# A change to a kernel

A Trainium2 kernel in raw Bass. Each change is traced through the code before it is run; then its result is given, and at the end why.

## The inputs

From the reference program:

~~~python
kernel_name = 'mk_gnn_resnorm_d1_gnn_r8_773186'
_drawn_inputs = setup_inputs
def setup_inputs(seed: int=0):
    np.random.seed(seed)
    _w = jnp.asarray
    def _rec_inputs():
        import jax
        import jax.numpy as jnp
        _gk = jax.random.key(seed)
        x = -0.000202 + 1 * jax.random.normal(jax.random.fold_in(_gk, 1), (6250, 128), jnp.float32)
        _s = jax.random.randint(jax.random.fold_in(_gk, 2), (50000,), 0, 6250, jnp.int32)
        _d = jax.random.randint(jax.random.fold_in(_gk, 3), (50000,), 0, 6250, jnp.int32)
        _loop = jnp.arange(6250, dtype=jnp.int32)
        src = jnp.concatenate([_s, _d, _loop])
        dst = jnp.concatenate([_d, _s, _loop])
        _o = jnp.argsort(dst, stable=True)
        src = src[_o]
        dst = dst[_o]
        edge_type_8 = jax.random.randint(jax.random.fold_in(_gk, 12), (106250,), 0, 8, jnp.int32)
        return (x, src, dst, edge_type_8)
    x, src, dst, edge_type_8 = _rec_inputs()
    def _L0_gnn_setup():
        import jax, jax.numpy as jnp
        import numpy as np
        N = 6250
        E = 200000
        D = 128
        R = 8
        L = 3
        def _rgcn_layer(x, src, dst, edge_type, W, W_root, b):
            n = x.shape[0]
            out = x @ W_root + b
            x_src = x[src]
            for r in range(R):
                mask = (edge_type == r).astype(x.dtype)
                agg = jax.ops.segment_sum(x_src * mask[:, None], dst, num_segments=n)
                cnt = jax.ops.segment_sum(mask, dst, num_segments=n)
                mean = agg / jnp.maximum(cnt, 1.0)[:, None]
                out = out + mean @ W[r]
            return out
        key = jax.random.key(seed)
        ks = jax.random.split(key, 6)
        x = jax.random.normal(ks[0], (N, D), dtype=jnp.float32)
        edge_index = jax.random.randint(ks[1], (2, E), 0, N)
        edge_type = jax.random.randint(ks[2], (E,), 0, R)
        scale = 1.0 / np.sqrt(D)
        Ws = jax.random.normal(ks[3], (L, R, D, D), dtype=jnp.float32) * scale
        W_roots = jax.random.normal(ks[4], (L, D, D), dtype=jnp.float32) * scale
        bs = jnp.zeros((L, D), dtype=jnp.float32)
        return {'x': x, 'edge_index': edge_index, 'edge_type': edge_type, 'Ws': Ws, 'W_roots': W_roots, 'bs': bs}
    _L0_gnn_all = _L0_gnn_setup()
    _L0_gnn_in = {k: v for k, v in _L0_gnn_all.items() if k in ('Ws', 'W_roots', 'bs')}
    del _L0_gnn_all
    return {'x': x, 'src': src, 'dst': dst, 'edge_type_8': edge_type_8, 'L0_gnn_Ws': _L0_gnn_in['Ws'], 'L0_gnn_W_roots': _L0_gnn_in['W_roots'], 'L0_gnn_bs': _L0_gnn_in['bs']}
def setup_inputs(seed=0):
    import zlib
    import numpy as np
    out = dict(_drawn_inputs(seed))
    spreads = {'L0_gnn_bs': (0.0, 0.1)}
    factors = {}
    for name, (base, spread) in spreads.items():
        noise = np.random.default_rng([zlib.crc32(name.encode()), seed]).standard_normal(out[name].shape)
        drawn = base * np.exp(spread * noise) if base else spread * noise
        out[name] = jnp.asarray(drawn.astype(out[name].dtype))
    for name, factor in factors.items():
        out[name] = (out[name] * factor).astype(out[name].dtype)
    return out
~~~

## The kernel

This version passes the check below. Parts that the changes do not touch are left out, as marked.

~~~python
from contextlib import ExitStack
import concourse.bass as bass
from concourse import mybir
F32 = mybir.dt.float32
BF16 = mybir.dt.bfloat16
I32 = mybir.dt.int32
ALU = mybir.AluOpType
ACT = mybir.ActivationFunctionType
AX = mybir.AxisListType
N = 6250
E = 106250
D = 128
R = 8
L = 3
P = 128
EPS = 1e-5
RAW = -(-E // (P * P))
FULL = E // (P * P)
TAIL = (E - FULL * P * P) // P
# ... lines 20 to 32 stand in the diff
BWIN = 32
CT = 8
PARTS = 3
NO_TYPE = 2000
BLK = 512
# ... lines 38 to 43 stand in the diff
def rgcn(nc, x, src, dst, typ, Ws, Wr, bs, out, table):
    with ExitStack() as ctx:
        def sb(name, shape, dt):
            return ctx.enter_context(nc.sbuf_tensor(name, shape, dt))
        def sem(name):
            return ctx.enter_context(nc.semaphore(name))
        def pair(name):
            return [sem(f"{name}{i}") for i in range(2)]
        ident = sb("ident", [P, P], F32)
# ... lines 53 to 55 left out
        iota_bf = sb("iota_bf", [P, P, CT], BF16)
        ones = sb("ones", [1, P], F32)
        eps = sb("eps", [P, 1], F32)
# ... lines 59 to 75 stand in the diff
        over_f = key[0:1, :]
        reach_f = weight[0:1, 0:NT]
        first_f = sb("first_f", [1, NI], F32)
        count_k = sb("count_k", [1, NI + 1], I32)
        base_0 = sb("base_0", [1, NT + AHEAD * GT], I32)
        base_k = sb("base_k", [1, NT + AHEAD * GT], I32)
        bucket_0 = sb("bucket_0", [1, NT + AHEAD * GT], I32)
# ... lines 83 to 97 stand in the diff
        inv_parts = sb("inv_parts", [P, BPAD, PARTS], BF16)
        with ExitStack() as early:
            def sb_early(name, shape, dt):
                return early.enter_context(nc.sbuf_tensor(name, shape, dt))
            iota_i = sb_early("iota_i", [P, P], I32)
            raw_src = sb_early("raw_src", [P, RAW, P], I32)
            raw_dst = sb_early("raw_dst", [P, RAW, P], I32)
            raw_typ = sb_early("raw_typ", [P, RAW, P], I32)
            bkt_i = sb_early("bkt_i", [P, RAW, P], I32)
# ... lines 107 to 114 stand in the diff
        w_root = sb("w_root", [D, D], F32)
        bias = sb("bias", [D, 1], F32)
        stats = sb("stats", [P, NS, 6], F32)
        moments = sb("moments", [P, NB * TB, 2], F32)
        std = sb("std", [P, NB * TB], F32)
        rstd = sb("rstd", [P, NB * TB], F32)
        shift = sb("shift", [P, NB * TB], F32)
        ps_a = [ctx.enter_context(nc.psum_tensor(f"ps_a{i}", [P, BLK], F32)) for i in range(2)]
        ps_o = [ctx.enter_context(nc.psum_tensor(f"ps_o{i}", [P, BLK], F32)) for i in range(2)]
        ps_r = [ctx.enter_context(nc.psum_tensor(f"ps_r{i}", [P, BLK], F32)) for i in range(2)]
        ps_c = ps_a
        ps_w = [ctx.enter_context(nc.psum_tensor(f"ps_w{i}", [P, BLK], F32)) for i in range(2)]
# ... lines 127 to 134 left out
        const_ready = sem("const_ready")
        raw_cleared = sem("raw_cleared")
        dve_step = sem("dve_step")
        act_step = sem("act_step")
# ... lines 139 to 142 left out
        index_ready = sem("index_ready")
# ... lines 144 to 151 left out
        cell_full = pair("cell_full")
        cell_free = pair("cell_free")
        turned_full = pair("turned_full")
        turned_free = pair("turned_free")
        windows_full = sem("windows_full")
        weights_full = pair("weights_full")
        weights_free = pair("weights_free")
        weights_step = sem("weights_step")
        h_ready = sem("h_ready")
        w_ready = sem("w_ready")
        w_used = sem("w_used")
        root_added = sem("root_added")
# ... lines 164 to 175 stand in the diff
        o_full = pair("o_full")
        o_free = pair("o_free")
        r_full_act = pair("r_full_act")
        r_full_dve = pair("r_full_dve")
        r_free = pair("r_free")
# ... lines 181 to 188 left out
        def take(eng, credit):
            eng.wait_ge(credit, 1)
            eng.sem_inc(credit, -1)
        def load_value(eng, ap, lo, hi, why):
            _, v = nc.values_load_multi_w_load_instructions(
                ap, engines=[eng.engine], min_val=lo, max_val=hi, skip_runtime_bounds_check_because=why)
# ... lines 195 to 197 left out
        def load_bases(eng, start, n):
            return load_value(eng, base_k[0:1, bass.ds(start, n)], 0, N, "the chip clamps them to N")
        def load_buckets(eng, start, n):
            return load_value(eng, bucket_k[0:1, bass.ds(start, n)], 0, BUCKETS,
                              "the chip clamps them to the number of buckets")
        def block_cols(n):
            return min(BLK, N - n * BLK)
        def tile_rows(n):
# ... lines 206 to 211 stand in the diff
            cut = FULL * P * P
            sp.wait_ge(raw_cleared, 3)
            for raw, flat, landed in ((raw_dst, dst, dst_in), (raw_typ, typ, typ_in), (raw_src, src, src_in)):
# ... lines 215 to 230 left out
            sp.dma_start(x_rows[0:NTAIL, NS - 1, :], x[whole:N, :]).then_inc(x_in, 16)
# ... lines 232 to 241 left out
            with sp.Fori(1, L) as layer:
                take(sp, w_used)
                load_weights(layer, layer * 48 + 48)
                for n in range(NB):
                    take(sp, rows_full[n % 2])
                    lo, cols = n * BLK, block_cols(n)
                    if cols == BLK:
                        sp.dma_start(table[lo:lo + BLK, :].rearrange("(t p) d -> p t d", p=P),
                                     rows[:, n * TB:(n + 1) * TB, :]).then_inc(table_in, 16)
                    else:
                        sp.dma_start(table[lo:N, :], rows[0:cols, n * TB, :]).then_inc(table_in, 16)
                sp.wait_ge(table_in, layer * (16 * NB))
# ... lines 254 to 257 left out
            sp.dma_start(x_again[0:NTAIL, NS - 1, :], x[whole:N, :]).then_inc(x_in, 16)
            for n in range(NB):
                take(sp, out_full)
                lo, cols = n * BLK, block_cols(n)
                if cols == BLK:
                    sp.dma_start(out[lo:lo + BLK, :].rearrange("(t p) d -> p t d", p=P),
                                 rows[:, n * TB:(n + 1) * TB, :]).then_inc(out_in, 16)
                else:
                    sp.dma_start(out[lo:N, :], rows[0:cols, n * TB, :]).then_inc(out_in, 16)
            sp.wait_ge(out_in, 16 * NB)
        @block.gpsimd
        def _(pool):
# ... lines 270 to 272 left out
            nc.gpsimd.memset(ident[:, :], 0.0).then_inc(const_step, 1)
            nc.gpsimd.memset(eps[:, :], EPS).then_inc(const_ready, 1)
            nc.gpsimd.iota(iota_i[:, :], pattern=[[1, P]], base=0, channel_multiplier=0).then_inc(const_ready, 1)
            pool.wait_ge(const_step, 1)
# ... lines 277 to 291 stand in the diff
                gather_pass(x)
            with pool.Fori(1, L):
                take(pool, table_ready)
                with pool.Fori(0, count_of):
                    gather_pass(table)
        @block.vector
        def _(dve):
            def done(ins):
                ins.then_inc(dve_step, 1)
                dve.wait_ge(dve_step, 1)
                dve.sem_inc(dve_step, -1)
            dve.wait_ge(dst_in, 16 * (4 + NT - FULL * P - TAIL - 1))
            nc.vector.tensor_scalar(bkt_i[:, :, :], raw_dst[:, :, :], WIN.bit_length() - 1, None,
# ... lines 305 to 321 left out
            dve.wait_ge(const_ready, 3)
# ... lines 323 to 333 left out
            for row in (base_f, span_f):
                for b in range(2):
                    lo, hi = b * BLK, min((b + 1) * BLK, RAW * P)
                    take(dve, r_full_dve[b])
                    done(nc.vector.tensor_copy(row[0:1, lo:hi], ps_r[b][0:1, 0:hi - lo]))
                    dve.sem_inc(r_free[b], 1)
# ... lines 340 to 364 left out
            def cells(start, q):
                b = q % 2
                take(dve, cell_free[b])
                nc.vector.tensor_tensor(
                    oh_cell[:, b, :, :],
                    cell_t[:, bass.ds(start + q * GT, GT)].unsqueeze(1).broadcast_to([P, P, GT]),
                    iota_bf[:, :, 0:GT], ALU.is_equal).then_inc(cell_full[b], 1)
            def count_cells(unit, g):
                take(dve, count_cell_free[g % 2])
                nc.vector.tensor_tensor(
                    count_cell[:, g % 2, :, :],
                    cell_t[:, bass.ds(unit * CH + g * CT, CT)].unsqueeze(1).broadcast_to([P, P, CT]),
                    iota_bf[:, :, :], ALU.is_equal).then_inc(count_cell_full[g % 2], 1)
            def add_counts(entry, h):
                start = load_value(dve, count_k[0:1, bass.ds(entry, 1)], 0, BUCKETS,
                                   "the chip clamps them to the number of buckets")[0]
                here = inverse[:, bass.ds(start, BWIN)]
                done(nc.vector.tensor_tensor(here, here, ps_c[h][:, 0:BWIN], ALU.add))
                dve.sem_inc(count_free[h], 1)
            take(dve, bkt_rows_ready)
            for b in range(2):
                lo, hi = b * BLK, min((b + 1) * BLK, NT)
# ... lines 387 to 392 stand in the diff
                    for h in range(2):
                        unit = two * 2 + h
                        nc.vector.tensor_tensor(
                            count_bkt[:, h, :, :].rearrange("p w (g t) -> p w g t", t=CT),
                            crel_bf[:, bass.ds(unit * CH, CH)].rearrange("p (g t) -> p g t", t=CT)
                            .unsqueeze(1).broadcast_to([P, BWIN, CH // CT, CT]),
                            iota_bf[:, 0:BWIN, :].unsqueeze(2).broadcast_to([P, BWIN, CH // CT, CT]),
                            ALU.is_equal)\
                            .then_inc(bkt_full[h], 1)
                        for g in range(CH // CT):
# ... lines 403 to 406 left out
                add_counts(NI, 1)
                nc.vector.tensor_scalar(count_k[:, :], count_k[:, :], float(BWIN), float(BUCKETS),
                                        ALU.add, ALU.min)
                done(nc.vector.tensor_scalar(crel_k[:, :], crel_k[:, :], float(BWIN), None, ALU.subtract))
            done(nc.vector.tensor_scalar(inverse[:, :], inverse[:, :], 1.0, None, ALU.max))
            done(nc.vector.reciprocal(inverse[:, :], inverse[:, :]))
            done(nc.vector.tensor_copy(inv_parts[:, :, 0], inverse[:, :]))
# ... lines 414 to 451 stand in the diff
                done(nc.vector.scalar_tensor_tensor(key[:, :], rel_k[:, :], float(WIN), key[:, :],
                                                    ALU.is_lt, ALU.mult))
            def weigh(first, q, t):
                b, col = q % 2, first + (q * GT + t)
                ins = nc.vector.tensor_scalar(
                    onehot[:, b, t, :], iota_1[:, :], key[:, bass.ds(col, 1)],
                    weight[:, bass.ds(col, 1)], ALU.is_equal, ALU.mult)
                if t + 1 == GT:
# ... lines 460 to 550 stand in the diff
                ins.then_inc(stats_in, 1)
            def take_moments(n):
                dve.wait_ge(stats_in, n + 1)
                for s in blocks_of(n):
                    part = tile_rows(s)
                    ins = nc.vector.bn_aggr(moments[0:part, s, :], stats[0:part, s, :])
                ins.then_inc(var_ready, 1)
            def invert(n):
                dve.wait_ge(std_ready, n + 1)
                part, lo, hi = tile_rows(n * TB), n * TB, n * TB + len(blocks_of(n))
                nc.vector.reciprocal(rstd[0:part, lo:hi], std[0:part, lo:hi]).then_inc(rstd_ready, 1)
                dve.wait_ge(rstd_ready, n + 1)
                nc.vector.scalar_tensor_tensor(shift[0:part, lo:hi], moments[0:part, lo:hi, 0], -1.0,
# ... lines 564 to 566 left out
            for n in range(NB + 3):
                if n < NB:
                    add_residual(n)
                if 0 <= n - 1 < NB:
                    take_stats(n - 1)
                if 0 <= n - 2 < NB:
# ... lines 573 to 575 left out
        @block.scalar
        def _(act):
            def done(ins):
# ... lines 579 to 586 stand in the diff
                    take(act, r_full_act[b])
                    done(nc.scalar.copy(to[:, lo:hi], ps_r[b][:, 0:hi - lo]))
                    act.sem_inc(r_free[b], 1)
            to_columns(brel_t)
# ... lines 591 to 608 stand in the diff
            done(nc.scalar.activation(out_t[:, N:NPAD], ident[:, 0:WIN], ACT.Copy, scale=0.0))
            def turned(q):
                b = q % 2
# ... lines 612 to 631 stand in the diff
                    take(act, r_full_act[b])
                    done(nc.scalar.activation(out_t[:, n * BLK:n * BLK + cols], ps_r[b][:, 0:cols],
                                              ACT.Identity, bias=bias[:, 0:1]))
                    act.sem_inc(r_free[b], 1)
                if last:
                    act.sem_inc(h_free, 1)
# ... lines 638 to 665 stand in the diff
                    part, lo, hi = tile_rows(n * TB), n * TB, n * TB + len(blocks_of(n))
                    act.wait_ge(var_ready, n + 1)
                    nc.scalar.activation(std[0:part, lo:hi], moments[0:part, lo:hi, 1], ACT.Sqrt,
                                         bias=eps[0:part, 0:1]).then_inc(std_ready, 1)
                if n > 0:
                    act.wait_ge(shift_ready, n)
                    for s in blocks_of(n - 1):
                        part = tile_rows(s)
                        ins = nc.scalar.activation(rows[0:part, s, :], rows[0:part, s, :], ACT.Identity,
                                                   bias=shift[0:part, s:s + 1], scale=rstd[0:part, s:s + 1])
                    ins.then_inc(out_full, 1)
        @block.tensor
        def _(pe):
            for b in range(2):
                pe.sem_inc(r_free[b], 1)
# ... lines 681 to 687 left out
            pe.wait_ge(const_ready, 3)
            take(pe, low_ready)
            for cols in (low, high):
                for b in range(2):
                    take(pe, r_free[b])
                    for n in range(b * TB, min((b + 1) * TB, RAW)):
                        ins = nc.tensor.matmul(ps_r[b][0:1, (n - b * TB) * P:(n - b * TB + 1) * P],
                                               cols[:, n:n + 1], ident[:, :], start=True, stop=True)
                    ins.then_inc(r_full_dve[b], 1)
            def to_columns(raw):
                for b in range(2):
                    take(pe, r_free[b])
                    for n in range(b * TB, min((b + 1) * TB, RAW)):
                        ins = nc.tensor.transpose(ps_r[b][:, (n - b * TB) * P:(n - b * TB + 1) * P],
                                                  raw[:, n, :], ident[:, :])
                    ins.then_inc(r_full_act[b], 1)
            take(pe, bkt_ready)
            to_columns(f_bkt)
            to_columns(f_cell)
            take(pe, src_ready)
            to_columns(f_src)
            take(pe, rel_ready)
            to_columns(f_dst)
            to_columns(f_typ)
            take(pe, reach_ready)
            for b in range(2):
                lo, hi = b * BLK, min((b + 1) * BLK, NT)
# ... lines 715 to 729 stand in the diff
            with pe.Fori(0, counts_of):
                take(pe, count_free[1])
                nc.tensor.matmul(ps_c[1][:, 0:BWIN], zeros[:, :], zeros[:, 0:BWIN], start=True, stop=True)\
                    .then_inc(count_cell_free[1], 1)
                with pe.Fori(0, NI // 2):
                    for h in range(2):
                        take(pe, bkt_full[h])
                        take(pe, count_free[h])
                        for g in range(CH // CT):
                            take(pe, count_cell_full[g % 2])
                            for t in range(CT):
                                tile = g * CT + t
                                ins = nc.tensor.matmul(ps_c[h][:, 0:BWIN], count_cell[:, g % 2, :, t],
                                                       count_bkt[:, h, :, tile],
                                                       start=(tile == 0), stop=(tile == CH - 1))
                            ins.then_inc(count_cell_free[g % 2], 1)
# ... lines 746 to 769 stand in the diff
            pe.reg_mov(done_of, 0)
# ... lines 771 to 780 stand in the diff
                b = u % 2
                take(pe, sums_full[b])
                take(pe, o_free[b])
                for r in range(R):
                    ins = nc.tensor.matmul(ps_o[b][:, 0:PAIR * WIN], w_rel[:, r, :],
                                           sums[:, b, r, :, :].rearrange("p t w -> p (t w)"),
                                           start=(r == 0), stop=(r == R - 1))
# ... lines 788 to 846 stand in the diff
    import concourse.bacc as _bacc
    from concourse import mybir as _mybir
# ... lines 849 to 855 left out
    out = nc.dram_tensor("out_rows", (N, D), F32, kind="ExternalOutput").ap()
    table = nc.dram_tensor("node_table", (N, D), F32, kind="Internal").ap()
# ... lines 858 to 860 left out
~~~

## The check

Each version is built for the chip and then run in the instruction-level simulator with its race detector on. The run must end, and the outputs must be finite and agree with the reference within bounds. A version can fail by a data race, a semaphore race, a deadlock, NaN or inf, wrong values, a read of memory that it has not written, or a refusal by the build. The simulator fills memory that was never written with NaN and refuses most reads of bytes that still belong to an earlier tile.

## Change 1, to the kernel above

~~~diff
--- before.py
+++ after.py
@@ -20,13 +20,15 @@
 REST = E - FULL * P * P - TAIL * P
 CH = 32
 GT = 4
-G = CH // GT
-LOOK = 4
-AHEAD = 3 * LOOK
+G = 26
+LOOKS = [0, 4, 8, 13, 17, 21, 26]
+AHEAD = G // 2
 PAIR = 2 * GT
 NI = -(-E // (P * CH))
 assert NI % 2 == 0
 NT = NI * CH
+assert NT % (G * GT) == 0
+NL = NT // (G * GT)
 WIN = 16
 KEYS = R * WIN
 BUCKETS = -(-N // WIN)
@@ -38,6 +40,7 @@
 NB = -(-N // BLK)
 NS = -(-N // P)
 TB = BLK // P
+BANKS = 6
 NTAIL = N - (NS - 1) * P
 NPAD = N + WIN
 BPAD = BUCKETS + BWIN
@@ -59,17 +62,17 @@
         low = sb("low", [P, RAW], F32)
         high = sb("high", [P, RAW], F32)
         low_bkt = sb("low_bkt", [P, RAW], F32)
-        src_t = sb("src_t", [P, RAW * P], I32)
+        src_t = sb("src_t", [P, max(RAW * P, NT + G * GT)], I32)
         rel_t = sb("rel_t", [P, RAW * P], F32)
         typ_t = sb("typ_t", [P, RAW * P], F32)
         cell_t = sb("cell_t", [P, RAW * P], BF16)
         brel_t = sb("brel_t", [P, RAW * P], F32)
         rel_k = sb("rel_k", [P, NT], F32)
         brel_k = sb("brel_k", [P, NT + AHEAD * GT], F32)
-        crel_k = rel_k
         crel_bf = sb("crel_bf", [P, NT], BF16)
         key = sb("key", [P, NT], F32)
         weight = sb("weight", [P, NT + AHEAD * GT], F32)
+        crel_k = weight[:, 0:NT]
         base_f = sb("base_f", [1, RAW * P], F32)
         span_f = sb("span_f", [1, RAW * P], F32)
         bucket_f = brel_k[0:1, 0:NT]
@@ -83,15 +86,15 @@
         bucket_k = sb("bucket_k", [1, NT + AHEAD * GT], I32)
         span_i = sb("span_i", [1, 5], I32)
         passes = sb("passes", [1, 2], I32)
-        idx = sb("idx", [P, 2, G, GT], I32)
-        ring = sb("ring", [P, 2, G, GT, D], F32)
+        idx = sb("idx", [P, G, GT], I32)
+        ring = sb("ring", [P, G, GT, D], F32)
         onehot = sb("onehot", [P, 2, GT, KEYS], F32)
         oh_cell = sb("oh_cell", [P, 2, P, GT], BF16)
         count_cell = sb("count_cell", [P, 2, P, CT], BF16)
         count_bkt = sb("count_bkt", [P, 2, BWIN, CH], BF16)
         oh_cell_t = sb("oh_cell_t", [P, 2, GT * P], BF16)
-        oh_bkt = sb("oh_bkt", [P, LOOK * GT, 2], BF16)
-        picked = sb("picked", [P, LOOK * GT, 2, PARTS], F32)
+        oh_bkt = sb("oh_bkt", [P, G * GT, 2], BF16)
+        picked = sb("picked", [P, G * GT, 2, PARTS], F32)
         sums = sb("sums", [D, 2, R, PAIR, WIN], F32)
         inverse = sb("inverse", [P, BPAD], F32)
         inv_rest = sb("inv_rest", [P, BPAD], F32)
@@ -107,8 +110,10 @@
             node_i = raw_dst
         h_t = sb("h_t", [D, NB * BLK], F32)
         out_t = sb("out_t", [D, NS * P], F32)
-        rows = sb("rows", [P, NB * TB, D], F32)
-        f_src, f_dst, f_typ, f_bkt, f_cell = (rows[:, n * RAW:(n + 1) * RAW, :] for n in range(5))
+        slots = ring[:, :, :, :].rearrange("p g t d -> p (g t) d")
+        rows = slots[:, 0:NB * TB, :]
+        f_src, f_dst, f_typ, f_bkt, f_cell = (
+            slots[:, G * GT - (n + 1) * RAW:G * GT - n * RAW, :] for n in range(5))
         x_rows = out_t[:, :].rearrange("p (t d) -> p t d", d=D)
         x_again = h_t[:, 0:NS * P].rearrange("p (t d) -> p t d", d=D)
         w_rel = sb("w_rel", [D, R, D], F32)
@@ -164,12 +169,14 @@
         sums_ready = [sem(f"sums_ready_{e}") for e in ("pe", "act")]
         rows_full = pair("rows_full")
         table_ready = sem("table_ready")
-        idx_full = [[sem(f"idx_full{h}_{q}") for q in range(G)] for h in range(2)]
-        gathered = [[sem(f"gathered{h}_{q}") for q in range(G)] for h in range(2)]
+        idx_full = [sem(f"idx_full{q}") for q in range(G)]
+        gathered = [sem(f"gathered{q}") for q in range(G)]
+        block_full = [sem(f"block_full{i}") for i in range(BANKS)]
+        block_free = [sem(f"block_free{i}") for i in range(BANKS)]
         oh_full = pair("oh_full")
         oh_free = pair("oh_free")
         a_full = pair("a_full")
-        a_free = pair("a_free")
+        a_free = sem("a_free")
         sums_full = pair("sums_full")
         sums_free = pair("sums_free")
         added = sem("added")
@@ -206,6 +213,7 @@
             return min(P, N - n * P)
         def blocks_of(n):
             return range(n * TB, min((n + 1) * TB, NS))
+        banks = ps_r + ps_a + ps_o
         block = ctx.enter_context(nc.Block())
         @block.sync
         def _(sp):
@@ -277,15 +285,14 @@
             nc.gpsimd.affine_select(out=ident[:, :], in_=ident[:, :], compare_op=ALU.not_equal, fill=1.0,
                                     base=0, pattern=[[-1, P]], channel_multiplier=1).then_inc(const_ready, 1)
             def gather_pass(source):
-                with pool.Fori(0, NI // 2):
-                    for h in range(2):
-                        for q in range(G):
-                            take(pool, idx_full[h][q])
-                            for t in range(GT):
-                                nc.gpsimd.indirect_dma_start(
-                                    out=ring[:, h, q, t, :], out_offset=None, in_=source,
-                                    in_offset=bass.IndirectOffsetOnAxis(ap=idx[:, h, q, t:t + 1], axis=0))\
-                                  .then_inc(gathered[h][q], 16)
+                with pool.Fori(0, NL):
+                    for q in range(G):
+                        take(pool, idx_full[q])
+                        for t in range(GT):
+                            nc.gpsimd.indirect_dma_start(
+                                out=ring[:, q, t, :], out_offset=None, in_=source,
+                                in_offset=bass.IndirectOffsetOnAxis(ap=idx[:, q, t:t + 1], axis=0))\
+                              .then_inc(gathered[q], 16)
             take(pool, passes_ready[2])
             count_of = load_passes(pool)
             with pool.Fori(0, count_of):
@@ -387,6 +394,20 @@
                 take(dve, r_full_dve[b])
                 done(nc.vector.tensor_tensor(crel_k[:, lo:hi], brel_t[:, lo:hi], ps_r[b][:, 0:hi - lo], ALU.add))
                 dve.sem_inc(r_free[b], 1)
+            for n in range(0, NB, 2):
+                take(dve, block_full[n % BANKS])
+                cols = block_cols(n)
+                done(nc.vector.tensor_copy(h_t[:, n * BLK:n * BLK + cols], banks[n % BANKS][:, 0:cols]))
+                dve.sem_inc(block_free[n % BANKS], 1)
+            dve.sem_inc(h_ready, 1)
+            take(dve, index_ready)
+            done(nc.vector.tensor_copy(src_t[:, NT:NT + G * GT], src_t[:, 0:G * GT]))
+            def first_windows():
+                nc.vector.tensor_copy(base_k[:, :], base_0[:, :])
+                nc.vector.tensor_copy(bucket_k[:, :], bucket_0[:, :])
+                nc.vector.tensor_copy(brel_k[:, :], brel_t[:, 0:NT + AHEAD * GT])
+                done(nc.vector.tensor_copy(rel_k[:, :], rel_t[:, 0:NT]))
+            first_windows()
             with dve.Fori(0, counts_of):
                 done(nc.vector.tensor_copy(crel_bf[:, :], crel_k[:, :]))
                 with dve.Fori(0, NI // 2) as two:
@@ -414,38 +435,31 @@
             done(nc.vector.tensor_tensor(inv_rest[:, :], inverse[:, :], inv_parts[:, :, 0], ALU.subtract))
             done(nc.vector.tensor_copy(inv_parts[:, :, 1], inv_rest[:, :]))
             done(nc.vector.tensor_tensor(inv_parts[:, :, 2], inv_rest[:, :], inv_parts[:, :, 1], ALU.subtract))
-            take(dve, index_ready)
-            done(nc.vector.tensor_copy(src_t[:, NT:NT + 2 * CH], src_t[:, 0:2 * CH]))
-            def first_windows():
-                nc.vector.tensor_copy(base_k[:, :], base_0[:, :])
-                nc.vector.tensor_copy(bucket_k[:, :], bucket_0[:, :])
-                nc.vector.tensor_copy(brel_k[:, :], brel_t[:, 0:NT + AHEAD * GT])
-                done(nc.vector.tensor_copy(rel_k[:, :], rel_t[:, 0:NT]))
             def next_windows():
                 nc.vector.tensor_scalar(base_k[:, :], base_k[:, :], float(WIN), float(N), ALU.add, ALU.min)
                 nc.vector.tensor_scalar(bucket_k[:, :], bucket_k[:, :], 1.0, float(BUCKETS), ALU.add, ALU.min)
                 nc.vector.tensor_scalar(brel_k[:, :], brel_k[:, :], 1.0, None, ALU.subtract)
                 done(nc.vector.tensor_scalar(rel_k[:, :], rel_k[:, :], float(WIN), None, ALU.subtract))
-            def which_bucket(start):
+            def which_bucket(start, tiles):
                 nc.vector.tensor_tensor(
-                    oh_bkt[:, :, :],
-                    brel_k[:, bass.ds(start, LOOK * GT)].unsqueeze(2).broadcast_to([P, LOOK * GT, 2]),
-                    iota_bf[:, 0:2, 0].unsqueeze(1).broadcast_to([P, LOOK * GT, 2]), ALU.is_equal)\
+                    oh_bkt[:, 0:tiles, :],
+                    brel_k[:, bass.ds(start, tiles)].unsqueeze(2).broadcast_to([P, tiles, 2]),
+                    iota_bf[:, 0:2, 0].unsqueeze(1).broadcast_to([P, tiles, 2]), ALU.is_equal)\
                     .then_inc(weights_step, 1)
-            def pick(r):
+            def pick(r, tiles):
                 take(dve, weights_full[r])
                 take(dve, weights_step)
                 nc.vector.tensor_tensor(
-                    picked[:, :, :, :],
-                    ps_w[r][:, 0:LOOK * GT * 2 * PARTS].rearrange("p (c w k) -> p c w k", w=2, k=PARTS),
-                    oh_bkt[:, :, :].unsqueeze(3).broadcast_to([P, LOOK * GT, 2, PARTS]), ALU.mult)\
+                    picked[:, 0:tiles, :, :],
+                    ps_w[r][:, 0:tiles * 2 * PARTS].rearrange("p (c w k) -> p c w k", w=2, k=PARTS),
+                    oh_bkt[:, 0:tiles, :].unsqueeze(3).broadcast_to([P, tiles, 2, PARTS]), ALU.mult)\
                     .then_inc(weights_step, 1)
-            def add_parts(start, r):
+            def add_parts(start, r, tiles):
                 take(dve, weights_step)
                 dve.sem_inc(weights_free[r], 1)
-                nc.vector.tensor_reduce(weight[:, bass.ds(start, LOOK * GT)],
-                                        picked[:, :, :, :].rearrange("p c w k -> p c (w k)"), AX.X, ALU.add)\
-                    .then_inc(weights_step, 1)
+                nc.vector.tensor_reduce(weight[:, bass.ds(start, tiles)],
+                                        picked[:, 0:tiles, :, :].rearrange("p c w k -> p c (w k)"),
+                                        AX.X, ALU.add).then_inc(weights_step, 1)
             def keys():
                 done(nc.vector.tensor_tensor(key[:, :], typ_t[:, 0:NT], rel_k[:, :], ALU.add))
                 done(nc.vector.scalar_tensor_tensor(key[:, :], rel_k[:, :], 0.0, key[:, :], ALU.is_ge, ALU.mult))
@@ -460,91 +474,96 @@
                     ins.then_inc(oh_full[b], 1)
             def refill(first, q):
                 take(dve, oh_free[q % 2])
-                nc.vector.tensor_copy(idx[:, q // G, q % G, :],
-                                      src_t[:, bass.ds(first + (2 * CH + q * GT), GT)])\
-                  .then_inc(idx_full[q // G][q % G], 1)
+                nc.vector.tensor_copy(idx[:, q, :], src_t[:, bass.ds(first + (G + q) * GT, GT)])\
+                  .then_inc(idx_full[q], 1)
             def add_out(start, q, t):
                 b, at = q // 2 % 2, (q % 2 * GT + t) * WIN
                 here = out_t[:, bass.ds(start[t], WIN)]
                 take(dve, added)
                 nc.vector.tensor_tensor(here, here, ps_o[b][:, at:at + WIN], ALU.add).then_inc(added, 1)
             def slot(first, q):
-                looks = q % LOOK == 0 and q < 2 * G
-                at, r = first + (q + AHEAD - 2 * LOOK) * GT, q // LOOK % 2
-                if q < 2 * G:
+                looks = q in LOOKS[:-1]
+                if looks:
+                    u = LOOKS.index(q) - 2
+                    r, lo = u % 2, LOOKS[u % (len(LOOKS) - 1)]
+                    tiles = (LOOKS[u % (len(LOOKS) - 1) + 1] - lo) * GT
+                    at = first + ((lo if u >= 0 else lo - G) + AHEAD) * GT
+                if q < G:
                     refill(first, q)
                     cells(first + AHEAD * GT, q)
                 if looks:
-                    which_bucket(at)
+                    which_bucket(at, tiles)
                 if q >= 2:
                     start = load_bases(dve, first + (q - 2) * GT, GT)
                     if q % 2 == 0:
                         take(dve, o_full[(q - 2) // 2 % 2])
                         dve.sem_inc(sums_free[(q - 2) // 2 % 2], 1)
                 for t in range(GT):
-                    if q + 2 < 2 * G:
+                    if q + 2 < G:
                         weigh(first, q + 2, t)
                     if q >= 2:
                         add_out(start, q - 2, t)
                     if looks and t == 0:
-                        pick(r)
+                        pick(r, tiles)
                     if looks and t == 2:
-                        add_parts(at, r)
+                        add_parts(at, r, tiles)
                 if looks:
                     take(dve, weights_step)
                 if q >= 2 and q % 2 == 1:
                     dve.wait_ge(added, 1)
                     dve.sem_inc(o_free[(q - 2) // 2 % 2], 1)
             def layer_sums():
-                first_windows()
                 with dve.Fori(0, count_of):
                     dve.sem_inc(windows_full, 1)
                     keys()
+                    first_looked = (LOOKS[4] - LOOKS[3]) * GT
                     for q in range(AHEAD):
-                        cells(0, q)
-                        if q == LOOK:
-                            which_bucket(0)
-                            pick(1)
-                            add_parts(0, 1)
+                        cells(-GT, q + 1)
+                        if q == LOOKS[4] - LOOKS[3]:
+                            which_bucket(0, first_looked)
+                            pick(1, first_looked)
+                            add_parts(0, 1, first_looked)
                             take(dve, weights_step)
                     take(dve, root_added)
-                    with dve.Fori(0, NI // 2) as two:
-                        first = two * (2 * CH)
+                    with dve.Fori(0, NL) as it:
+                        first = it * (G * GT)
                         for q in range(2):
                             for t in range(GT):
                                 weigh(first, q, t)
-                        for q in range(2 * G + 2):
+                        for q in range(G + 2):
                             slot(first, q)
+                    dve.wait_ge(added, 1)
+                    for s in sums_ready:
+                        dve.sem_inc(s, 1)
                     for r in range(2):
                         take(dve, weights_full[r])
                         dve.sem_inc(weights_free[r], 1)
                     take(dve, windows_free)
                     next_windows()
-                dve.wait_ge(added, 1)
-                for s in sums_ready:
-                    dve.sem_inc(s, 1)
             dve.sem_inc(added, 1)
             with dve.Fori(0, L - 1):
                 layer_sums()
                 for n in range(0, NB, 2):
-                    take(dve, r_full_dve[0])
+                    take(dve, block_full[n % BANKS])
                     part, tiles = tile_rows(n * TB), len(blocks_of(n))
                     done(nc.vector.tensor_scalar(
                         rows[0:part, n * TB:n * TB + tiles, :],
-                        ps_r[0][0:part, 0:tiles * D].rearrange("p (t d) -> p t d", d=D), 0.0, None, ALU.max))
-                    dve.sem_inc(r_free[0], 1)
+                        banks[n % BANKS][0:part, 0:tiles * D].rearrange("p (t d) -> p t d", d=D),
+                        0.0, None, ALU.max))
                     dve.sem_inc(rows_full[0], 1)
+                    dve.sem_inc(block_free[n % BANKS], 1)
+                first_windows()
             layer_sums()
             def add_residual(n):
-                b, part, tiles = n % 2, tile_rows(n * TB), len(blocks_of(n))
-                take(dve, r_full_dve[b])
+                b, part, tiles = n % BANKS, tile_rows(n * TB), len(blocks_of(n))
+                take(dve, block_full[b])
                 nc.vector.tensor_tensor(
                     rows[0:part, n * TB:n * TB + tiles, :], x_again[0:part, n * TB:n * TB + tiles, :],
-                    ps_r[b][0:part, 0:tiles * D].rearrange("p (t d) -> p t d", d=D), ALU.add)\
+                    banks[b][0:part, 0:tiles * D].rearrange("p (t d) -> p t d", d=D), ALU.add)\
                     .then_inc(residual_in, 1)
             def take_stats(n):
                 dve.wait_ge(residual_in, n + 1)
-                dve.sem_inc(r_free[n % 2], 1)
+                dve.sem_inc(block_free[n % BANKS], 1)
                 for s in blocks_of(n):
                     part = tile_rows(s)
                     ins = nc.vector.bn_stats(stats[0:part, s, :], rows[0:part, s, :])
@@ -579,8 +598,9 @@
                 ins.then_inc(act_step, 1)
                 act.wait_ge(act_step, 1)
                 act.sem_inc(act_step, -1)
-            for b in range(2):
-                act.sem_inc(a_free[b], 1)
+            act.sem_inc(a_free, 1)
+            act.wait_ge(const_ready, 3)
+            nc.scalar.activation(std[:, 0:1], eps[:, :], ACT.Sqrt)
             def to_columns(to):
                 for b in range(2):
                     lo, hi = b * BLK, min((b + 1) * BLK, RAW * P)
@@ -591,18 +611,19 @@
             to_columns(cell_t)
             act.sem_inc(bkt_rows_ready, 1)
             to_columns(src_t)
-            for h in range(2):
-                for q in range(G):
-                    at = h * CH + q * GT
-                    nc.scalar.copy(idx[:, h, q, :], src_t[:, at:at + GT]).then_inc(idx_full[h][q], 1)
+            early = G - -(-5 * RAW // GT)
+            for q in range(early):
+                nc.scalar.copy(idx[:, q, :], src_t[:, q * GT:(q + 1) * GT]).then_inc(idx_full[q], 1)
             to_columns(rel_t)
             to_columns(typ_t)
             act.sem_inc(index_ready, 1)
-            for n in range(NB):
-                b, cols = n % 2, block_cols(n)
-                take(act, r_full_act[b])
-                done(nc.scalar.copy(h_t[:, n * BLK:n * BLK + cols], ps_r[b][:, 0:cols]))
-                act.sem_inc(r_free[b], 1)
+            for q in range(early, G):
+                nc.scalar.copy(idx[:, q, :], src_t[:, q * GT:(q + 1) * GT]).then_inc(idx_full[q], 1)
+            for n in range(1, NB, 2):
+                take(act, block_full[n % BANKS])
+                cols = block_cols(n)
+                done(nc.scalar.copy(h_t[:, n * BLK:n * BLK + cols], banks[n % BANKS][:, 0:cols]))
+                act.sem_inc(block_free[n % BANKS], 1)
             act.sem_inc(h_ready, 1)
             take(act, passes_ready[1])
             count_of = load_passes(act)
@@ -612,20 +633,16 @@
                 take(act, r_full_act[b])
                 act.sem_inc(cell_free[b], 1)
                 take(act, turned_free[b])
-                done(nc.scalar.copy(oh_cell_t[:, b, :], ps_r[b][:, :]))
-                act.sem_inc(r_free[b], 1)
-                act.sem_inc(turned_full[b], 1)
+                nc.scalar.copy(oh_cell_t[:, b, :], ps_r[b][:, :]).then_inc(turned_full[b], 1)
             def evacuate(q):
                 a, b, at = q % 2, q // 2 % 2, q % 2 * GT
                 take(act, a_full[a])
                 act.sem_inc(oh_free[a], 1)
                 if q % 2 == 0:
                     take(act, sums_free[b])
-                done(nc.scalar.copy(sums[:, b, :, at:at + GT, :].rearrange("p r t w -> p t r w"),
-                                    ps_a[a][:, :].rearrange("p (t r w) -> p t r w", r=R, t=GT)))
-                act.sem_inc(a_free[a], 1)
-                if q % 2 == 1:
-                    act.sem_inc(sums_full[b], 1)
+                nc.scalar.copy(sums[:, b, :, at:at + GT, :].rearrange("p r t w -> p t r w"),
+                               ps_a[a][:, :].rearrange("p (t r w) -> p t r w", r=R, t=GT))\
+                  .then_inc(a_free if q % 2 == 0 else sums_full[b], 1)
             def root_and_sums(last=False):
                 for n in range(NB):
                     b, cols = n % 2, block_cols(n)
@@ -638,28 +655,28 @@
                 with act.Fori(0, count_of):
                     act.sem_inc(root_added, 1)
                     for q in range(AHEAD):
-                        turned(q)
-                    with act.Fori(0, NI // 2):
+                        turned(q + 1)
+                    with act.Fori(0, NL):
                         evacuate(0)
-                        for q in range(2 * G):
-                            if q + 1 < 2 * G:
+                        for q in range(G):
+                            if q + 1 < G:
                                 evacuate(q + 1)
                             if q >= 1:
                                 turned(q - 1)
-                        turned(2 * G - 1)
+                        turned(G - 1)
+                    take(act, sums_ready[1])
             with act.Fori(0, L - 1):
                 root_and_sums()
-                take(act, sums_ready[1])
                 for n in range(1, NB, 2):
-                    take(act, r_full_act[1])
+                    take(act, block_full[n % BANKS])
                     part, tiles = tile_rows(n * TB), len(blocks_of(n))
                     done(nc.scalar.activation(
                         rows[0:part, n * TB:n * TB + tiles, :],
-                        ps_r[1][0:part, 0:tiles * D].rearrange("p (t d) -> p t d", d=D), ACT.Relu))
-                    act.sem_inc(r_free[1], 1)
+                        banks[n % BANKS][0:part, 0:tiles * D].rearrange("p (t d) -> p t d", d=D), ACT.Relu))
                     act.sem_inc(rows_full[1], 1)
+                    act.sem_inc(block_free[n % BANKS], 1)
                 done(nc.scalar.activation(h_t[:, 0:N], out_t[:, 0:N], ACT.Relu))
-                act.sem_inc(h_ready, 1)
+                act.sem_inc(h_ready, 2)
             root_and_sums(last=True)
             for n in range(NB + 1):
                 if n < NB:
@@ -715,15 +732,29 @@
                 take(pe, r_free[b])
                 nc.tensor.matmul(ps_r[b][:, 0:hi - lo], ones[:, :], over_f[:, lo:hi], start=True, stop=True)\
                     .then_inc(r_full_dve[b], 1)
+            def take_r():
+                for b in range(2):
+                    take(pe, r_free[b])
+            def give_r():
+                for b in range(2):
+                    pe.sem_inc(r_free[b], 1)
+            def send_blocks(transpose):
+                for n in range(NB):
+                    if n >= BANKS:
+                        take(pe, block_free[n % BANKS])
+                    for s in blocks_of(n):
+                        ins = transpose(banks[n % BANKS], s, (s - n * TB) * P, tile_rows(s))
+                    ins.then_inc(block_full[n % BANKS], 1)
+                for i in range(BANKS):
+                    take(pe, block_free[i])
+            def to_features(bank, s, at, part):
+                return nc.tensor.transpose(bank[:, at:at + part], x_rows[0:part, s, :], ident[0:part, 0:part])
+            def to_rows(bank, s, at, part):
+                return nc.tensor.transpose(bank[0:part, at:at + D], out_t[:, s * P:s * P + part], ident[:, :])
             pe.wait_ge(x_in, 32)
-            for n in range(NB):
-                b = n % 2
-                take(pe, r_free[b])
-                for s in blocks_of(n):
-                    part, at = tile_rows(s), (s - n * TB) * P
-                    ins = nc.tensor.transpose(ps_r[b][:, at:at + part], x_rows[0:part, s, :],
-                                              ident[0:part, 0:part])
-                ins.then_inc(r_full_act[b], 1)
+            take_r()
+            send_blocks(to_features)
+            give_r()
             take(pe, passes_ready[0])
             count_of = load_passes(pe)
             counts_of = load_value(pe, passes[0:1, 1:2], 1, BUCKETS, "buckets over a window's")[0]
@@ -746,24 +777,25 @@
             def turn(q):
                 b = q % 2
                 take(pe, cell_full[b])
-                take(pe, r_free[b])
                 for t in range(GT):
                     ins = nc.tensor.matmul(ps_r[b][:, t * P:(t + 1) * P], oh_cell[:, b, :, t], ident_bf[:, :],
                                            start=True, stop=True)
                 ins.then_inc(r_full_act[b], 1)
-            def look_up(start, q, odd):
-                b, r = q % 2, (q // LOOK + odd) % 2
+            def look_up(start, q):
+                b = (q + G) % 2
+                u = max(i for i, lo in enumerate(LOOKS) if lo <= q % G)
+                r = u % 2
                 bucket = load_buckets(pe, start + q * GT, GT)
-                if q % LOOK == 0:
+                if q % G == LOOKS[u]:
                     take(pe, weights_free[r])
                 take(pe, turned_full[b])
                 for t in range(GT):
-                    at = (q % LOOK * GT + t) * 2 * PARTS
+                    at = ((q % G - LOOKS[u]) * GT + t) * 2 * PARTS
                     ins = nc.tensor.matmul(ps_w[r][:, at:at + 2 * PARTS], oh_cell_t[:, b, t * P:(t + 1) * P],
                                            inv_parts[:, bass.ds(bucket[t], 2), :].rearrange("p w k -> p (w k)"),
                                            start=True, stop=True)
                 ins.then_inc(turned_free[b], 1)
-                if q % LOOK == LOOK - 1:
+                if q % G + 1 == LOOKS[u + 1]:
                     nc.tensor.matmul(ps_w[r][:, BLK - 1:BLK], zeros[:, :], zeros[:, 0:1], start=True, stop=True)\
                         .then_inc(weights_full[r], 1)
             done_of = pe.alloc_register("gathers_done")
@@ -771,10 +803,11 @@
             def sum_edges(q, target):
                 b = q % 2
                 take(pe, oh_full[b])
-                take(pe, a_free[b])
-                pe.wait_ge(gathered[q // G][q % G], target)
+                if b == 0:
+                    take(pe, a_free)
+                pe.wait_ge(gathered[q], target)
                 for t in range(GT):
-                    ins = nc.tensor.matmul(ps_a[b][:, t * KEYS:(t + 1) * KEYS], ring[:, q // G, q % G, t, :],
+                    ins = nc.tensor.matmul(ps_a[b][:, t * KEYS:(t + 1) * KEYS], ring[:, q, t, :],
                                            onehot[:, b, t, :], start=True, stop=True)
                 ins.then_inc(a_full[b], 1)
             def apply_types(u):
@@ -788,59 +821,47 @@
                 ins.then_inc(o_full[b], 1)
             def root_and_sums():
                 take(pe, w_ready)
-                take(pe, h_ready)
+                for e in range(2):
+                    take(pe, h_ready)
                 for n in range(NB):
                     b, cols = n % 2, block_cols(n)
                     take(pe, r_free[b])
                     nc.tensor.matmul(ps_r[b][:, 0:cols], w_root[:, :], h_t[:, n * BLK:n * BLK + cols],
                                      start=True, stop=True).then_inc(r_full_act[b], 1)
+                take_r()
                 with pe.Fori(0, count_of):
                     take(pe, windows_full)
-                    for q in range(AHEAD):
-                        turn(q)
-                        if q > 0:
-                            look_up(0, q - 1, 1)
-                    look_up(0, AHEAD - 1, 1)
-                    with pe.Fori(0, NI // 2) as two:
+                    for q in range(-AHEAD, 0):
+                        turn(q + G)
+                        if q > -AHEAD:
+                            look_up(AHEAD * GT, q - 1)
+                    look_up(AHEAD * GT, -1)
+                    with pe.Fori(0, NL) as it:
                         pe.reg_add(done_of, done_of, GT * 16)
                         target = pe.snap(done_of)
-                        after = two * (2 * CH) + AHEAD * GT
+                        after = it * (G * GT) + AHEAD * GT
                         sum_edges(0, target)
-                        for q in range(2 * G):
-                            if q + 1 < 2 * G:
+                        for q in range(G):
+                            if q + 1 < G:
                                 sum_edges(q + 1, target)
                             if q % 2 == 1:
                                 apply_types(q // 2)
                             if q >= 1:
                                 turn(q - 1)
                             if q >= 2:
-                                look_up(after, q - 2, 0)
-                        turn(2 * G - 1)
-                        look_up(after, 2 * G - 2, 0)
-                        look_up(after, 2 * G - 1, 0)
+                                look_up(after, q - 2)
+                        turn(G - 1)
+                        look_up(after, G - 2)
+                        look_up(after, G - 1)
                     pe.sem_inc(windows_free, 1)
+                    take(pe, sums_ready[0])
             with pe.Fori(0, L - 1):
                 root_and_sums()
-                take(pe, sums_ready[0])
                 pe.sem_inc(w_used, 1)
-                for n in range(NB):
-                    b = n % 2
-                    take(pe, r_free[b])
-                    for s in blocks_of(n):
-                        part, at = tile_rows(s), (s - n * TB) * D
-                        ins = nc.tensor.transpose(ps_r[b][0:part, at:at + D],
-                                                  out_t[:, s * P:s * P + part], ident[:, :])
-                    ins.then_inc((r_full_dve, r_full_act)[b][b], 1)
+                send_blocks(to_rows)
+                give_r()
             root_and_sums()
-            take(pe, sums_ready[0])
-            for n in range(NB):
-                b = n % 2
-                take(pe, r_free[b])
-                for s in blocks_of(n):
-                    part, at = tile_rows(s), (s - n * TB) * D
-                    ins = nc.tensor.transpose(ps_r[b][0:part, at:at + D],
-                                              out_t[:, s * P:s * P + part], ident[:, :])
-                ins.then_inc(r_full_dve[b], 1)
+            send_blocks(to_rows)
 _INS = ["x", "src", "dst", "edge_type_8", "L0_gnn_Ws", "L0_gnn_W_roots", "L0_gnn_bs"]
 def kernel(**inputs):
     import numpy as _np
~~~

### Trace

1. Diff order:
   - Constants: G=26, LOOKS, AHEAD=13, NL, BANKS=6.
   - `src_t` widened; `crel_k` moves from `rel_k` to `weight`.
   - `idx` and `ring` lose the half index; `oh_bkt` and `picked` grow.
   - `rows` and the `f_*` views become views of `ring`.
   - Semaphores: single lists `idx_full` and `gathered`, new `block_full`/`block_free`, one `a_free`.
   - `banks = ps_r + ps_a + ps_o`.
   - Pool: one loop of NL trips over 26 groups.
   - DVE: even blocks of `h_t`, `first_windows` moved, look-ups of varying width, `sums_ready` per window.
   - ACT: early Sqrt, `idx` filled in two parts, `done` removed from `turned` and `evacuate`.
   - PE: `send_blocks`, `take_r`, `give_r`, `turn` without `r_free`, two takes of `h_ready`.

2. Sizes. RAW=7, NI=26, NT=832, G*GT=104, so NL=8 and both asserts hold. `src_t` is 936 wide. `brel_k` and `weight` are 884, and `brel_t` has 896, so the copy fits. The ring goes from 32768 B plus 26624 B of `rows` to 53248 B. The added bytes (`picked` 2112, `oh_bkt` 352, `idx` 160, `src_t` 160, small rest) stay below the 6144 saved. Space shrinks.

3. Does a gather overwrite `f_*` before PE transposes it? The views occupy slots 69 to 103 (`f_cell` lowest, 104-35=69). `early = 26 - 9 = 17`, so early gathers fill slots 0 to 67. The rest are released only after `to_columns(typ_t)`, whose `take(act, r_full_act[b])` follows every PE transpose of these views. No overlap there.

4. Does `rows` (slots 0 to 51) meet gathers later? The last trip's refills read `src_t[832+4q]`, copied from the head, and leave a credit in `idx_full`. Pool's next layer first executes `take(pool, table_ready)`, behind the DMAs that read `rows`. Earlier gathers were awaited by PE through `gathered[q]`. After the last layer no pass consumes the credits.

5. `weight` by hand. The preamble writes columns 0..15 (u=3). At q=0, u=-2: lo=17, at=first+16, 16 tiles. q=4: first+32, 20 tiles. q=8: first+52. q=13: first+68. q=17: first+84, 20 tiles. q=21: first+104, 16 tiles, the next trip's head. `weigh` at slot 2 needs first+16, written in slot 0; slot 6 needs first+32, written in slot 4; slot 11 needs first+52, written in slot 8. At first=728 the last write ends at 848. Cells and buckets reach 884, inside 896 and 884. The filling of the added padding of `base_0`/`bucket_0` stands in left-out lines.

6. Banks of the look-up. PE's preamble does u=3 (r=1), u=4 (r=0), u=5 (r=1). DVE picks u=3 after cells index 4, which PE's `look_up(-10)` needs, so `weights_free[1]` returns for u=5. In the main loop u=0 awaits slot 0's pick, and u=2 (PE trip 10) awaits slot 8, which needs `look_up(3)` at PE trip 5. No cycle. Two leftovers, u=4 and u=5, are taken at the window end.

7. `turn` no longer takes `r_free`, and `turned` returns `cell_free` before its copy. Can PE overwrite `ps_r[b]` under the copy? `turn(q+2)` follows `look_up(q)` in PE order, which took `turned_full[b]`, fired by the copy itself. At the end, `turn(25)` follows `look_up(23)`. The preamble has 13 groups with parity 1,0,...,1, then the main loop starts at 0; all three engines use that same parity. Two consecutive b=1 at a window change only lose overlap. Ordered.

8. `sum_edges` with odd b takes no credit. Before `sum_edges(q+1)` for odd q+1, PE trip q-1 ran `apply_types`, which took `sums_full` from `evacuate(q-1)`. So `ps_a[1]` has been read. For the even half of `sums`, `sum_edges(2u+2)` takes `a_free` before `apply_types(u)`. At u=12 there is no such take, and evacuate(25)'s increment covers evacuate(24). The Trainium skill states that ScalarE's queue is strict FIFO, and the two copies sit in that order on it. That supplies the order.

9. Thirteen pairs are odd, so u=12 and the next u=0 both use b=0. Slot 26 takes `o_full[0]` and returns `sums_free[0]`; slot 27 returns `o_free[0]`. The next `evacuate(0)` and `apply_types(0)` need these, and DVE reaches both slots without needing the next trip. Takes equal gives: seven for b=0, six for b=1.

10. `send_blocks`: 13 blocks, 7 takes inside plus 6 at the end, 13 returns. Even blocks use even banks, so DVE and ACT never share one. The PSUM rule is to guard by bank, and each reuse awaits `block_free`. Before it, `sums_ready[0]` covers `ps_o`, the last `sums_full` covers `ps_a`, and the look-ups cover `ps_r`. For x, `take_r` covers the crel reads of `ps_r`. `count` matmuls in `ps_a` follow all six returns.

11. `crel_k` in `weight` shares bytes with `reach_f`. The printed PE matmul reads `over_f` in `key`, not `reach_f`; DVE writes `crel_k` after that matmul's `r_full_dve`. Later `add_parts` follows the count loop on DVE. `first_windows` now fills `rel_k` before counts, which no longer touch it. Other readers of `reach_f` or `bucket_f` are in left-out lines.

12. `h_ready`: DVE and ACT each add 1 the first time, and PE takes 1 twice. Can PE start with one half of `h_t` missing? Two takes need both increments, so data is safe. Is it a semaphore race? DVE's increment precedes the count loop, and PE passes `take(pe, bkt_full[h])` before the first `h_ready` take, so that increment is ordered before it. ACT's increment is not ordered with the first wait; the second wait can be met only once it has arrived. The first wait needs nothing from ACT. Later layers have ACT alone adding 2. A strict checker could still object; the printed lines give no wrong order.

13. Rest. The early Sqrt reads `eps` after `const_ready` 3 and writes `std`, rewritten later on the same engine. `sums_ready` is incremented and taken once per window on both engines. `first_windows` runs once before each layer. `src_t[832:936]` is written after `index_ready`, while ACT's late idx copies read columns 68 to 103, which are disjoint.

14. Weighing: no deadlock, stale read or unguarded bank follows from the printed lines. The riskiest new access is the uncredited rewrite of `ps_r[b]` by `turn`, closed by `take(pe, turned_full[b])` in the preceding look-up. The remaining doubt is the two producers on `h_ready`, a possible semaphore race. A pass is forecast.

Verdict before the run: it passes the check (chance of passing: 68 in 100).

### Result

The version failed with a data race.

~~~text
RaceCondition: Single-core race (core 0)
WRITE(out_t) without proper synchronization with prior op READ(out_t) which is PE instruction #100, but this WRITE is only synchronized with PE instructions through #99.
Prior Instruction I-8205 :  PE Matmult out=[dt.float32@ps_r0_set:[[512, 128], [1, 106]]] in=[dt.float32@ident_set:[[128, 106], [1, 106]], dt.float32@out_t_set+6144:[[6272, 106], [1, 128]]] start_tensor_calc=True stop_tensor_calc=True is_transpose=True tile_size=(128, 128) tile_position=(0, 0)  update:S[block_full0]++1
Current Instruction I-6964 : ACT Activation out=[dt.float32@out_t_set+6250:[[6272, 128], [1, 16]]] in=[dt.float32@ident_set:[[128, 128], [1, 16]], 0, 0, 0] func=ActivationFunctionType.Copy  update:S[act_step]++1
~~~

## Trying a fix

The prior instruction, I-8205, is PE instruction #100: the transpose of x rows 6144 to 6249, reading `x_rows`, a view of `out_t`, at columns 6144 to 6271, and raising `block_full0`. It is block 12, as 12 % 6 = 0. The current one, I-6964, is ACT's clearing of `out_t[:, N:NPAD]`, columns 6250 to 6265. Formerly ACT took every block. Now `for n in range(1, NB, 2)` ends at block 11, so ACT knows PE only through #99; DVE takes block 12. ACT must see block 12 transposed before clearing. Swapping parities in this loop pair supplies that without a new semaphore and keeps the sharing. Step 12's doubt is met too: ACT's increment is ordered after neither the first `take(pe, h_ready)` nor DVE's increment. One wait for 2 counts both.

~~~diff
--- before.py
+++ after.py
@@ -395,5 +395,5 @@
                 done(nc.vector.tensor_tensor(crel_k[:, lo:hi], brel_t[:, lo:hi], ps_r[b][:, 0:hi - lo], ALU.add))
                 dve.sem_inc(r_free[b], 1)
-            for n in range(0, NB, 2):
+            for n in range(1, NB, 2):
                 take(dve, block_full[n % BANKS])
                 cols = block_cols(n)
@@ -620,5 +620,5 @@
             for q in range(early, G):
                 nc.scalar.copy(idx[:, q, :], src_t[:, q * GT:(q + 1) * GT]).then_inc(idx_full[q], 1)
-            for n in range(1, NB, 2):
+            for n in range(0, NB, 2):
                 take(act, block_full[n % BANKS])
                 cols = block_cols(n)
@@ -822,6 +822,6 @@
             def root_and_sums():
                 take(pe, w_ready)
-                for e in range(2):
-                    take(pe, h_ready)
+                pe.wait_ge(h_ready, 2)
+                pe.sem_inc(h_ready, -2)
                 for n in range(NB):
                     b, cols = n % 2, block_cols(n)
~~~

ACT now takes block 12, the last of the transposes, before clearing the pad, so the overlap at column 6250 is ordered. Counts stay at 13 blocks: seven on ACT, six on DVE, and banks remain split by parity. `h_ready` receives 2 before each wait in every layer, and no space is added. The risk is a later fault that this early stop hid, in `ring` views, bank reuse or left-out lines; the main loops have probably not run yet. Chance of passing: 74 in 100.

The patched version passed the check.

The run confirms the swap of parities: ACT clears the pad only after block 12 has been transposed. The patch cures the race and still shares the blocks; it was not run on a chip. The `h_ready` hunk was never tested alone, and no run shows a hazard there. The first take holds without it: DVE's increment, which PE knows by `take(pe, bkt_full[h])`, meets that take whether or not ACT's has arrived, and the second take needs ACT's. The values did not depend on the hunk, since the two takes of the failing version also held PE back until both increments had arrived.

## Why change 1 failed

The deciding rule is that a write must be ordered after every earlier read of its bytes, on whatever engine. Program order on ACT gives nothing against a read on PE; the Trainium skill's architecture overview says that the engines run in parallel and synchronize only through semaphores. Before the change `take(act, r_full_act[b])` in the loop over all blocks protected the clearing.

A chip is exposed: a write that came first would zero features 106 to 121 of the last 106 nodes (not run).

The trace in hindsight. Step 10 stopped short; what it says of the banks holds. It said "Even blocks use even banks, so DVE and ACT never share one" and checked only the PSUM side of `send_blocks`. The operand that PE reads, `x_rows`, was never followed to its alias `out_t`. No step visited the unchanged line `done(nc.scalar.activation(out_t[:, N:NPAD], ...))`.

Step 14 then forecast a pass with `h_ready` as the only remaining doubt. That was false, since this race follows from the printed lines: `x_rows = out_t[...]`, NB = 13, and a loop on ACT that leaves out the last block.

`take(act, passes_ready[1])` could not help: DVE's printed lines from its `h_t` copies to the count loop signal no `passes_ready`, and the counting itself needs the pass counts.

Step 12's doubt about `h_ready` is not borne out: DVE's increment is ordered before the first take and alone meets it, and the runs show no race there. The first message does not name that semaphore, and the patched version keeps both producers but replaces the two takes with one wait for 2.

To carry over. When a loop of semaphore takes is split between two engines, list each later read or write on either engine that relied on the takes now given away, above all the last trip's. Resolve views such as `x_rows` to their buffer before comparing columns.
